# A change to a kernel

A Trainium2 kernel in raw Bass. Each change is traced through the code before it is run; then its result is given, and at the end why.

## The inputs

From the reference program:

~~~python
kernel_name = 'mk_early_fusion_d1_tok_img256_r4_0afba8'
~~~

The reference program's inputs, by name, type and shape:

~~~text
x: float32 [16, 1, 224, 224]
txt: float32 [16, 32, 64]
L0_tok_pe_w: float32 [64, 1, 4, 4]
L0_tok_pe_b: float32 [64]
L0_tok_pe_ng: float32 [64]
L0_tok_pe_nb: float32 [64]
L0_tok_n1g: float32 [2, 64]
L0_tok_n1b: float32 [2, 64]
L0_tok_qkv_w: float32 [2, 192, 64]
L0_tok_qkv_b: float32 [2, 192]
L0_tok_rpb: float32 [2, 169, 8]
L0_tok_proj_w: float32 [2, 64, 64]
L0_tok_proj_b: float32 [2, 64]
L0_tok_n2g: float32 [2, 64]
L0_tok_n2b: float32 [2, 64]
L0_tok_w1: float32 [2, 256, 64]
L0_tok_b1: float32 [2, 256]
L0_tok_w2: float32 [2, 64, 256]
L0_tok_b2: float32 [2, 64]
L0_attn_ln_g: float32 [64]
L0_attn_ln_b: float32 [64]
L0_attn_fwd_w_ih: float32 [192, 64]
L0_attn_fwd_w_hh: float32 [192, 64]
L0_attn_fwd_b_ih: float32 [192]
L0_attn_fwd_b_hh: float32 [192]
L0_attn_rev_w_ih: float32 [192, 64]
L0_attn_rev_w_hh: float32 [192, 64]
L0_attn_rev_b_ih: float32 [192]
L0_attn_rev_b_hh: float32 [192]
L0_attn_gate_w: float32 [64, 128]
L0_attn_gate_b: float32 [64]
L0_attn_out_w: float32 [64, 64]
L0_attn_out_b: float32 [64]
L0_ffn_router_w: float32 [8, 64]
L0_ffn_w1: float32 [8, 64, 64]
L0_ffn_b1: float32 [8, 64]
L0_ffn_w2: float32 [8, 64, 64]
L0_ffn_b2: float32 [8, 64]
~~~

## The kernel

This version passes the check below. Parts that the changes do not touch are left out, as marked.

~~~python
import concourse.bass as bass
from concourse import mybir
from contextlib import ExitStack
F32 = mybir.dt.float32
F16 = mybir.dt.float16
ACT = mybir.ActivationFunctionType
ALU = mybir.AluOpType
AX = mybir.AxisListType
NIMG, HB, C = 16, 8, 64
WS, GRID = 7, 56
SHIFT = WS // 2
NTOK = GRID * GRID
NTXT = 32
S = NTOK + NTXT
NW = GRID // WS
SC = WS * GRID
WT = WS * WS
NH, HD = 8, 8
KP = 64
EPS = 1e-5
LN_EXP = "natural_log_exp_and_others"
N1G, N1B, N2G, N2B, QB, KB, VB, PB, B2, B1 = range(10)
LV = 13
PEB, PEG, PENB = 2 * LV, 2 * LV + 1, 2 * LV + 2
NVEC = 2 * LV + 3
WQ, WK, WV, WP, W1, W2 = 0, 1, 2, 3, 4, 8
LW = 12
def swin(nc, patches, wts, pew, vec, rpb, amask, hmask, consts, tok1, tok2):
    with ExitStack() as ctx:
        def sb(name, shape, dt=F32):
            return ctx.enter_context(nc.sbuf_tensor(name, shape, dt))
        def bank(name):
            return ctx.enter_context(nc.psum_tensor(name, [128, 512], F32))
        def sem(name):
            return ctx.enter_context(nc.semaphore(name))
# ... lines 36 to 59 left out
        R, RP = 4, 6
# ... lines 61 to 68 left out
        G = [bank(f"G{u}") for u in (0, 1)]
        O = [bank(f"O{u}") for u in (0, 1)]
        P = [bank(f"P{u}") for u in (0, 1)]
        T = [bank(f"T{u}") for u in (0, 1)]
# ... lines 73 to 93 left out
        scores, biased, max_ready, shifted = sem("scores"), sem("biased"), sem("max_ready"), sem("shifted")
        exps, sum_ready, rcp_ready, probs = sem("exps"), sem("sum_ready"), sem("rcp_ready"), sem("probs")
        transposed, pt_kept = sem("transposed"), sem("pt_kept")
        attended, o_kept = sem("attended"), sem("o_kept")
        projected, proj_biased, res_added = sem("projected"), sem("proj_biased"), sem("res_added")
        up_done, gelu_done, down_done = sem("up_done"), sem("gelu_done"), sem("down_done")
        block = ctx.enter_context(nc.Block())
        SUM_LAG, PROB_LAG, T_LAG, AV_LAG = 2, 3, 5, 6
        NS = 2 * 16
        def steps(eng, body, between=None):
            with eng.Fori(0, NW) as s:
                with eng.Fori(0, 4) as q:
# ... lines 106 to 127 left out
        def _(sp):
            for dst, src in ((w[:].rearrange("p a b c -> p (a b c)"), wts), (pe_w[:], pew), (v[:], vec),
                             (rpb_l[:].rearrange("p a b -> p (a b)"), rpb),
                             (am[:].rearrange("p a b -> p (a b)"), amask), (hm[:], hmask),
                             (ident[:], consts[0]), (center[:], consts[1]), (mean[:], consts[2])):
                sp.dma_start(dst, src).then_inc(weights_loaded, 16)
            def ends(layer, s, q, u, wraps):
                head = (WS - SHIFT) * GRID
                base = (q * 2 + u) * NTOK
                a = base + s * SC + (SHIFT * GRID if layer else 0)
                b = base if wraps else a + head
                return (a, 0, head), (b, head, SC)
            def body(layer, s, q, wraps):
                n = layer * NS + s * 4 + q
                for u in (0, 1):
                    sp.wait_ge(x_free, n * 2 + u + 1)
                    src, dst = (patches, px[u]) if layer == 0 else (tok1, x[u])
                    for at, c0, c1 in ends(0, s, q, u, False) if layer == 0 else ends(1, s, q, u, wraps):
                        sp.dma_start(dst[:, c0:c1], src[:, bass.ds(at, c1 - c0)]).then_inc(loaded[u], 16)
                for u in (0, 1):
                    sp.wait_ge(x_free, n * 2 + u + 3)
                    out = tok1 if layer == 0 else tok2
                    for at, c0, c1 in ends(layer, s, q, u, wraps):
                        sp.dma_start(out[:, bass.ds(at, c1 - c0)], xo[u][:, c0:c1]).then_inc(stored[u], 16)
            def between(k):
                if k == 0:
                    for u in (0, 1):
                        sp.wait_ge(stored[u], 32 * NS + 1)
            steps(sp, body, between)
            for u in (0, 1):
                sp.wait_ge(stored[u], 64 * NS + 1)
        @block.tensor
        def _(pe):
# ... lines 161 to 181 left out
            def body(layer, s, q, wraps):
                n = layer * NS + s * 4 + q
                m = n * 2
                W = lambda blk: w[:, layer, blk, :]
# ... lines 186 to 193 left out
                else:
                    norm("1", m, lambda u: None)
                for u in (0, 1):
                    pe.wait_ge(normed["1"], m + u + 1)
# ... lines 198 to 237 left out
                for u in (0, 1):
                    pe.wait_ge(normed["2"], m + u + 1)
                    for c in range(4):
                        if u == 1:
                            pe.wait_ge(gelu_done, m * 4 + c + 1)
                        mm((T + P)[c][:, 0:SC], W(W1 + c), xn[u][:, 0:SC], start=True, stop=True).then_inc(up_done, 1)
                for u in (0, 1):
                    pe.wait_ge(gelu_done, (m + u) * 4 + 4)
                    for c in range(4):
                        last = mm(O[u][:, 0:SC], W(W2 + c), gh[u][:, c, :], start=c == 0, stop=c == 3)
                    last.then_inc(down_done, 1)
            steps(pe, body)
        @block.scalar
        def _(act):
            A = nc.scalar.activation
            act.wait_ge(consts_ready, 1)
            def norm(k, m):
# ... lines 255 to 257 left out
                for u in (0, 1):
                    act.wait_ge(var_ready[k], m + u + 1)
                    A(lnv[u][:], O[u][:, 0:SC], ACT.Ln, bias=eps[:]).then_inc(log_ready[k], 1)
                    act.wait_ge(log_ready[k], m + u + 1)
                    A(rs[u][:], lnv[u][:], ACT.Exp, scale=-0.5).then_inc(rstd_ready[k], 1)
            def body(layer, s, q, wraps):
                n = layer * NS + s * 4 + q
                m = n * 2
                act.preload_act_table_set(LN_EXP)
                if layer == 0:
                    norm("p", m)
                norm("1", m)
                for u in (0, 1):
                    act.wait_ge(q_done, m + u + 1)
                    for h in (0, 1):
                        r = slice(64 * h, 64 * h + 64)
                        last = A(qbd[u][r, :, 64 * h:64 * h + WT], O[u][r, 0:SC].rearrange("p (w t) -> p w t", t=WT),
                                 ACT.Identity, bias=vf[r, layer, 0:1], scale=float(HD) ** -0.5)
                    last.then_inc(q_kept, 1)
                for u in (0, 1):
                    for b in (0, 1):
                        act.wait_ge(v_done, (m + u) * 2 + b + 1)
                        src = P[b][0:KP, :].rearrange("p (w h j e d) -> p w h j e d", w=4, h=2, j=4, e=2)
                        dst = vz[u][:, 4 * b:4 * b + 4].rearrange("p w (j s) -> p w j s", j=4)
                        for e in (0, 1):
                            r = slice(64 * e, 64 * e + 64)
                            for h in (0, 1):
                                c = 64 * h + HD * e
                                last = A(dst[r, :, :, c:c + HD], src[:, :, h, :, e, :], ACT.Copy)
                        last.then_inc(v_kept, 1)
                for i in range(16 + AV_LAG):
                    if i < 16:
                        act.wait_ge(shifted, m * 8 + i + 1)
                        A(ex[i % R][:], s2[i % R][:], ACT.Exp).then_inc(exps, 1)
                    if 0 <= i - T_LAG < 16:
                        j = i - T_LAG
                        act.wait_ge(transposed, m * 8 + j + 1)
                        A(pt[j % 2][:].rearrange("p a b -> p (a b)"), T[j % 2][:], ACT.Copy).then_inc(pt_kept, 1)
                    if i >= AV_LAG and (i - AV_LAG) % 4 == 3:
                        u, b = (i - AV_LAG) // 8, (i - AV_LAG) % 8 // 4
                        act.wait_ge(attended, (m + u) * 2 + b + 1)
                        for h in (0, 1):
                            r = slice(64 * h, 64 * h + 64)
                            last = A(ot[u][r, b * 4 * WT:(b + 1) * 4 * WT].rearrange("p (w t) -> p w t", t=WT),
                                     O[b][r, :].rearrange("p (w t) -> p w t", t=128)[:, :, 64 * h:64 * h + WT], ACT.Copy)
                        last.then_inc(o_kept, 1)
                for u in (0, 1):
                    act.wait_ge(projected, m + u + 1)
                    A(lnv[u][:], G[u][:, 0:SC], ACT.Identity, bias=vf[:, layer, 3:4]).then_inc(proj_biased, 1)
                norm("2", m)
                for u in (0, 1):
                    for c in range(4):
                        act.wait_ge(up_done, (m + u) * 4 + c + 1)
                        A(gh[u][:, c, :], (T + P)[c][:, 0:SC], ACT.Gelu, bias=vf[:, layer, 4 + c:5 + c]).then_inc(gelu_done, 1)
            steps(act, body)
        @block.gpsimd
        def _(pool):
            TT = nc.gpsimd.tensor_tensor
            def body(layer, s, q, wraps):
                n = layer * NS + s * 4 + q
                m = n * 2
                for i in range(16 + PROB_LAG):
                    if i < 16:
                        pool.wait_ge(max_ready, m * 8 + i + 1)
                        TT(s2[i % R][:], s1[i % R][:], mx[i % R][:].unsqueeze(2).broadcast_to([128, NH, WT]),
                           ALU.subtract).then_inc(shifted, 1)
                    if i >= PROB_LAG:
                        j = i - PROB_LAG
                        if j >= RP:
                            pool.wait_ge(transposed, m * 8 + j - RP + 1)
                        pool.wait_ge(rcp_ready, m * 8 + j + 1)
                        TT(pn[j % RP][:, :, 0:WT], ex[j % R][:], rc[j % R][:].unsqueeze(2).broadcast_to([128, NH, WT]),
                           ALU.mult).then_inc(probs, 1)
            pool.wait_ge(consts_ready, 1)
            steps(pool, body)
        @block.vector
        def _(dve):
            V = nc.vector
# ... lines 336 to 347 left out
            for l in (0, 1):
                V.tensor_scalar(vf[:, l, 0:1], vf[:, l, 0:1], float(HD) ** -0.5, None, ALU.mult)
                V.tensor_tensor(vf[:, l, 3:4], O[l][:, 0:1], v[:, l * LV + PB:l * LV + PB + 1], ALU.add)
                V.tensor_scalar(w[:, l, WQ:WV + 1, :], w[:, l, WQ:WV + 1, :], v[:, l * LV + N1G:l * LV + N1G + 1], None, ALU.mult)
                V.tensor_scalar(w[:, l, W1:W1 + 4, :], w[:, l, W1:W1 + 4, :], v[:, l * LV + N2G:l * LV + N2G + 1], None, ALU.mult)
            for c in (0, 1):
                last = V.tensor_copy(bias[:, c, :], rpb_l[:, 0, :])
# ... lines 355 to 358 left out
            def body(layer, s, q, wraps):
                n = layer * NS + s * 4 + q
                m = n * 2
                col = lambda k: v[:, k:k + 1]
                if layer == 0:
                    for u in (0, 1):
                        dve.wait_ge(embedded, m + u + 1)
                        V.tensor_scalar(x[u][:], G[u][:, 0:SC], col(PEB), None, ALU.add).then_inc(emb_biased, 1)
                    for u in (0, 1):
                        dve.wait_ge(rstd_ready["p"], m + u + 1)
                        V.tensor_tensor(lnv[u][:], G[u][:, 0:SC], rs[u][:], ALU.mult).then_inc(pre_affine, 1)
                        dve.wait_ge(pre_affine, m + u + 1)
                        V.tensor_scalar(x[u][:], lnv[u][:], col(PEG), col(PENB), ALU.mult, ALU.add).then_inc(x_ready, 1)
                for u in (0, 1):
                    dve.wait_ge(rstd_ready["1"], m + u + 1)
                    for (a, w0, nw, c0, c1), (b, *_) in zip(windowed(G[u][:, 0:SC], layer), windowed(rs[u][:], layer)):
                        last = V.tensor_tensor(window_cols(xn[u], w0, nw, c0, c1), a, b, ALU.mult)
                    last.then_inc(normed["1"], 1)
                def blockdiag(i):
                    u, a = i // 8, i % 8
                    if a == 0:
                        dve.wait_ge(k_done, m + u + 1)
                    V.scalar_tensor_tensor(kbd[i % 2][:], G[u][:, a * WT:(a + 1) * WT].unsqueeze(1).broadcast_to([128, NH, WT]),
                                           vf[:, layer, 1:2], hm[:].unsqueeze(2).broadcast_to([128, NH, WT]),
                                           ALU.add, ALU.mult).then_inc(kbd_ready, 1)
                blockdiag(0)
                for i in range(16 + SUM_LAG):
                    if i < 15:
                        blockdiag(i + 1)
                    if i < 16:
                        dve.wait_ge(scores, m * 8 + i + 1)
                        V.tensor_tensor(s1[i % R][:].rearrange("p h k -> p (h k)"), P[i % 2][:, 0:NH * WT],
                                        bias[:, 1 if i % 8 == NW - 1 else 0, :], ALU.add).then_inc(biased, 1)
                        dve.wait_ge(biased, m * 8 + i + 1)
                        V.tensor_reduce(mx[i % R][:], s1[i % R][:], AX.X, ALU.max).then_inc(max_ready, 1)
                    if i >= SUM_LAG:
                        j = i - SUM_LAG
                        dve.wait_ge(exps, m * 8 + j + 1)
                        V.tensor_reduce(sm[j % R][:], ex[j % R][:], AX.X, ALU.add).then_inc(sum_ready, 1)
                        dve.wait_ge(sum_ready, m * 8 + j + 1)
                        V.reciprocal(rc[j % R][:], sm[j % R][:]).then_inc(rcp_ready, 1)
                for u in (0, 1):
                    dve.wait_ge(proj_biased, m + u + 1)
                    for a, w0, nw, c0, c1 in windowed(x[u][:], layer):
                        last = V.tensor_tensor(a, window_cols(lnv[u], w0, nw, c0, c1), a, ALU.add)
                    last.then_inc(res_added, 1)
                for u in (0, 1):
                    dve.wait_ge(rstd_ready["2"], m + u + 1)
                    V.tensor_tensor(xn[u][:, 0:SC], G[u][:, 0:SC], rs[u][:], ALU.mult).then_inc(normed["2"], 1)
                for u in (0, 1):
                    dve.wait_ge(down_done, m + u + 1)
                    dve.wait_ge(stored[u], n * 32 + 1)
                    V.scalar_tensor_tensor(xo[u][:], O[u][:, 0:SC], col(layer * LV + B2), x[u][:],
                                           ALU.add, ALU.add).then_inc(x_free, 1)
# ... lines 413 to 419 left out
ROW = GRID * HB
HSCALE = 4096.0
WSCALE = 256.0
T16 = 16
NBLK = S // T16
def prepare(nc, consts, tok, txt, xparts, resid):
    Q = 4
    with ExitStack() as ctx:
        def sb(name, shape, dt=F32):
            return ctx.enter_context(nc.sbuf_tensor("b_" + name, shape, dt))
        def sem(name):
            return ctx.enter_context(nc.semaphore("b_" + name))
# ... lines 432 to 434 left out
        x, sq, l1, l2, r1, r2, xs, res = (each(k) for k in ("x", "sq", "l1", "l2", "r1", "r2", "xs", "res"))
        xa, xb = each("xa", F16), each("xb", F16)
        G = [ctx.enter_context(nc.psum_tensor(f"b_G{u}", [128, 512], F32)) for u in range(Q)]
        O = [ctx.enter_context(nc.psum_tensor(f"b_O{u}", [128, 512], F32)) for u in range(Q)]
        consts_loaded, ready = sem("consts_loaded"), sem("ready")
        loaded = [sem(f"loaded{u}") for u in range(Q)]
        stored = [sem(f"stored{u}") for u in range(Q)]
        centered, squared, var_ready, logs, rstd, hi, full, norm1, done = (
            sem(k) for k in ("centered", "squared", "var_ready", "logs", "rstd", "hi", "full", "norm1", "done"))
        block = ctx.enter_context(nc.Block())
        def tiles(eng, body):
# ... lines 446 to 453 left out
        def _(sp):
            sp.dma_start(center[:], consts[1]).then_inc(consts_loaded, 16)
            sp.dma_start(mean[:], consts[2]).then_inc(consts_loaded, 16)
            rows = tok.rearrange("p (b t) -> p b t", b=HB)
            def load(tile, u, nt):
                src = rows[:, :, bass.ds(tile * GRID, nt)] if nt == GRID else txt.rearrange("p (b t) -> p b t", b=HB)
                sp.dma_start(x[u][:, 0:HB * nt].rearrange("p (b t) -> p b t", b=HB), src).then_inc(loaded[u], 16)
            def store(tile, u, nt):
                sp.wait_ge(done, tile + 1)
                at = bass.ds(tile * ROW, HB * nt)
                for dst, t in ((xparts[0], xa[u]), (xparts[1], xb[u]), (resid, res[u])):
                    sp.dma_start(dst[:, at], t[:, 0:HB * nt]).then_inc(stored[u], 16)
            for u in range(Q):
                load(u, u, GRID)
            with sp.Fori(0, GRID // Q - 1) as n:
                for u in range(Q):
                    store(n * Q + u, u, GRID)
                    load(n * Q + Q + u, u, GRID)
            for u in range(Q):
                store(GRID - Q + u, u, GRID)
                if u == 0:
                    load(GRID, 0, NTXT)
            store(GRID, 0, NTXT)
            for u in range(Q):
                sp.wait_ge(stored[u], 48 * (GRID // Q + (u == 0)) + 1)
        @block.tensor
        def _(pe):
            pe.wait_ge(consts_loaded, 32)
            def body(n, us, nt):
                m, w = n * Q, HB * nt
                for u in us:
                    pe.wait_ge(loaded[u], 16 * n + 16)
                    nc.tensor.matmul(G[u][:, 0:w], center[:], x[u][:, 0:w], start=True, stop=True).then_inc(centered, 1)
                for u in us:
                    pe.wait_ge(squared, m + u + 1)
                    nc.tensor.matmul(O[u][:, 0:w], mean[:], sq[u][:, 0:w], start=True, stop=True).then_inc(var_ready, 1)
            tiles(pe, body)
        @block.scalar
        def _(act):
            A = nc.scalar.activation
            act.wait_ge(ready, 1)
            act.preload_act_table_set(LN_EXP)
            def body(n, us, nt):
                m, w = n * Q, HB * nt
                for u in us:
                    act.wait_ge(centered, m + u + 1)
                    A(sq[u][:, 0:w], G[u][:, 0:w], ACT.Square).then_inc(squared, 1)
                for u in us:
                    act.wait_ge(var_ready, m + u + 1)
                    A(l1[u][:, 0:w], O[u][:, 0:w], ACT.Ln, bias=eps[:, 0:1])
                    A(l2[u][:, 0:w], O[u][:, 0:w], ACT.Ln, bias=eps[:, 1:2], scale=1.0 + EPS).then_inc(logs, 1)
                    act.wait_ge(logs, m + u + 1)
                    A(r1[u][:, 0:w], l1[u][:, 0:w], ACT.Exp, scale=-0.5)
                    A(r2[u][:, 0:w], l2[u][:, 0:w], ACT.Exp, scale=-0.5).then_inc(rstd, 1)
            tiles(act, body)
        @block.vector
        def _(dve):
            V = nc.vector
            V.memset(eps[:, 0:1], EPS)
            V.memset(eps[:, 1:2], EPS * EPS)
            for u in range(Q):
                V.memset(l1[u][:, 0:1], 0.0).then_inc(stored[u], 1)
            V.memset(res[0][:], 0.0).then_inc(ready, 1)
            dve.wait_ge(ready, 1)
            def body(n, us, nt):
                m = n * Q
                for u in us:
                    dve.wait_ge(rstd, m + u + 1)
                    dve.wait_ge(stored[u], n * 48 + 1)
                    c = by_image(G[u], nt)
                    V.scalar_tensor_tensor(by_token(xa[u], nt), c, HSCALE, by_image(r2[u], nt), ALU.mult, ALU.mult).then_inc(hi, 1)
                    V.scalar_tensor_tensor(by_token(xs[u], nt), c, HSCALE, by_image(r2[u], nt), ALU.mult, ALU.mult).then_inc(full, 1)
                    V.tensor_tensor(by_token(l1[u], nt), c, by_image(r1[u], nt), ALU.mult).then_inc(norm1, 1)
                    dve.wait_ge(full, m + u + 1)
                    V.tensor_tensor(xb[u][:, 0:HB * nt], xs[u][:, 0:HB * nt], xa[u][:, 0:HB * nt], ALU.subtract)
                    dve.wait_ge(norm1, m + u + 1)
                    V.tensor_tensor(by_token(res[u], nt), by_token(l1[u], nt), by_image(x[u], nt), ALU.add).then_inc(done, 1)
            tiles(dve, body)
def gru(nc, consts, wih, whh, gvec, xparts, hist):
    B, T = NIMG, T16
    with ExitStack() as ctx:
        def sb(name, shape, dt=F32):
            return ctx.enter_context(nc.sbuf_tensor("g_" + name, shape, dt))
        def sem(name):
            return ctx.enter_context(nc.semaphore("g_" + name))
# ... lines 539 to 541 left out
        ident = sb("ident", [128, 128])
        ident_s = sb("ident_s", [128, 128], F16)
        bias = sb("bias", [128, 4])
        gb = vecs[:, 1:8]
        wi_f = sb("wi_f", [128, 2, 3, C])
        wi1 = sb("wi1", [128, 2, 2, 3, C], F16)
        wi2 = sb("wi2", [128, 2, 2, 3, C], F16)
        wh1, wh2 = sb("wh1", [128, 3, 128], F16), sb("wh2", [128, 3, 128], F16)
        bias_f = sb("bias_f", [128, 4, T * B])
        bias1, bias2 = sb("bias1", [128, 4, T * B], F16), sb("bias2", [128, 4, T * B], F16)
        x = sb("x", [128, 2, 2, 2, T, HB], F16)
        h = sb("h", [128, 2, T, B])
        zero = sb("zero", [128, B], F16)
        rz, pre_n = sb("rz", [128, 2, B, 2]), sb("pre_n", [128, B, 2])
        n_, omz, zh, zn = (sb(k, [128, B]) for k in ("n", "omz", "zh", "zn"))
        one_s = sb("one_s", [128, 1])
        zh1, zh2, zn1, zn2 = (sb(k, [128, B], F16) for k in ("zh1", "zh2", "zn1", "zn2"))
        RZ = [ctx.enter_context(nc.psum_tensor(f"g_RZ{u}", [128, 2, T, B], F32)) for u in (0, 1)]
        NX = [ctx.enter_context(nc.psum_tensor(f"g_NX{u}", [128, T, B, 2], F32)) for u in (0, 1)]
        BP = ctx.enter_context(nc.psum_tensor("g_BP", [128, 512], F32))
        weights_loaded, bias_products, link, ready = sem("weights_loaded"), sem("bias_products"), sem("link"), sem("ready")
        x_loaded = [sem("x_loaded0"), sem("x_loaded1")]
        h_stored, h_ready = sem("h_stored"), sem("h_ready")
# ... lines 565 to 576 left out
        def _(sp):
            for dst, src in ((wi[:].rearrange("p a b c -> p (a b c)"), wih), (flat(wh[:]), whh), (vecs[:], gvec),
                             (ident[:], consts[0])):
                sp.dma_start(dst, src).then_inc(weights_loaded, 16)
            def load(k, u):
                for p in (0, 1):
                    sp.dma_start(flat(x[:, u, 0, p]), xparts[p][:, bass.ds(k * (T * HB), T * HB)]).then_inc(x_loaded[u], 16)
                    sp.dma_start(flat(x[:, u, 1, p]), xparts[p][:, bass.ds((NBLK - 1 - k) * (T * HB), T * HB)])\
                        .then_inc(x_loaded[u], 16)
            load(0, 0)
            load(1, 1)
            def body(i, first, last):
                for u in (0, 1):
                    k = i * 2 + u
                    sp.wait_ge(h_ready, (k + 1) * T)
                    sp.dma_start(hist[:, bass.ds(k * (T * B), T * B)], flat(h[:, u])).then_inc(h_stored, 16)
                    if not last:
                        load(k + 2, u)
            blocks(sp, body)
            sp.wait_ge(h_stored, 16 * NBLK)
        PROJ = [(g, d, half, w, p) for g in range(3) for d in (0, 1) for half in (0, 1)
                for w, p in ((wi1, 0), (wi2, 0), (wi1, 1))]
        @block.tensor
        def _(pe):
            def mm(dst, a, b, start=False):
                return nc.tensor.matmul(dst, a, b, start=start, stop=True, skip_group_check=True)
# ... lines 603 to 606 left out
            last.then_inc(bias_products, 1)
            pe.wait_ge(ready, 1)
            def set_biases(u):
                for bank, c in ((RZ[u], 0), (NX[u], 2)):
# ... lines 611 to 633 left out
            def body(i, first, last):
                for u in (0, 1):
                    k = i * 2 + u
                    more = not (last and u == 1)
                    for j in range(T):
                        s = k * T + j
                        if more and j == 0:
                            pe.wait_ge(x_loaded[1 - u], (i + 1 + u) * 64)
                            set_biases(1 - u)
                        if more and j > 0:
                            for q in range(3 * (j - 1), min(3 * j, len(PROJ))):
                                project(1 - u, q)
                        if more or j < T - 1:
                            to = (u, j + 1) if j < T - 1 else (1 - u, 0)
                            pe.wait_ge(zh1_ready, s + 1)
                            state(zh1, *to, low=False)
                            pe.wait_ge(zh2_ready, s + 1)
                            state(zh2, *to, low=True)
                            pe.wait_ge(zn1_ready, s + 1)
                            state(zn1, *to, low=False)
                            pe.wait_ge(zn2_ready, s + 1)
                            state(zn2, *to, low=True, last=True)
            blocks(pe, body)
        @block.scalar
        def _(act):
            unscale = 1.0 / (HSCALE * WSCALE)
            def body(i, first, last):
                for u in (0, 1):
                    for j in range(T):
                        s = (i * 2 + u) * T + j
                        act.wait_ge(gates_ready, s + 1)
                        nc.scalar.activation(rz[:, :, :, 1], RZ[u][:, :, j, :], ACT.Sigmoid, scale=unscale).then_inc(rz_ready, 1)
                        act.wait_ge(rz_ready, s + 1)
                        nc.scalar.activation(omz[:], rz[:, 1, :, 1], ACT.Identity, scale=-HSCALE, bias=one_s[:])
                        act.wait_ge(pre_n_ready, s + 1)
                        nc.scalar.activation(n_[:], pre_n[:, :, 1], ACT.Tanh, scale=unscale).then_inc(n_ready, 1)
            blocks(act, body)
        @block.vector
        def _(dve):
            V = nc.vector
            count = [0]
            def chain(op):
                count[0] += 1
                op.then_inc(link, 1)
                dve.wait_ge(link, count[0])
            dve.wait_ge(weights_loaded, 4 * 16)
            for t in (wi1, wi2, h, zero, bias_f, rz):
                chain(V.memset(t[:], 0.0))
            chain(V.memset(one_s[:], HSCALE))
            dve.wait_ge(bias_products, 1)
            chain(V.tensor_tensor(bias[:, 0:3], BP[:, 0:3], gb[:, 0:3], ALU.add))
            chain(V.tensor_tensor(bias[:, 0:2], bias[:, 0:2], gb[:, 3:5], ALU.add))
            chain(V.tensor_copy(bias[:, 3:4], gb[:, 5:6]))
            chain(V.tensor_scalar(bias[:], bias[:], WSCALE, None, ALU.mult))
            chain(V.tensor_scalar(ident_s[:], ident[:], HSCALE, None, ALU.mult))
            chain(V.tensor_scalar(wi_f[:], wi[:], vecs[:, 0:1], WSCALE, ALU.mult, ALU.mult))
            chain(V.tensor_scalar(wh[:], wh[:], WSCALE, None, ALU.mult))
            for half in (0, 1):
                r = slice(C * half, C * half + C)
                chain(V.tensor_copy(wi1[r, half], wi_f[r]))
                chain(V.tensor_tensor(wi2[r, half], wi_f[r], wi1[r, half], ALU.subtract))
            chain(V.tensor_copy(wh1[:], wh[:]))
            chain(V.tensor_tensor(wh2[:], wh[:], wh1[:], ALU.subtract))
            for q in (0, 1):
                chain(V.tensor_scalar(bias_f[:, q, :], bias_f[:, q, :], bias[:, q:q + 1], None, ALU.add))
            side = flat(bias_f[:, 2:4]).rearrange("p (c e) -> p c e", e=2)
            for e, q in ((0, 3), (1, 2)):
                chain(V.tensor_scalar(side[:, :, e], side[:, :, e], bias[:, q:q + 1], None, ALU.add))
            chain(V.tensor_copy(bias1[:], bias_f[:]))
            V.tensor_tensor(bias2[:], bias_f[:], bias1[:], ALU.subtract).then_inc(ready, 1)
            def body(i, first, last):
                for u in (0, 1):
                    k = i * 2 + u
                    for j in range(T):
                        s = k * T + j
                        before = h[:, u, j - 1] if j else h[:, 1 - u, T - 1]
                        dve.wait_ge(rz_ready, s + 1)
                        dve.wait_ge(nh_ready, s + 1)
                        V.tensor_tensor_scan(pre_n[:].rearrange("p b e -> p (b e)"), rz[:, 0].rearrange("p b e -> p (b e)"),
                                             NX[u][:, j].rearrange("p b e -> p (b e)"), 0.0, ALU.mult, ALU.add)\
                            .then_inc(pre_n_ready, 1)
                        if not (first and s == 0):
                            dve.wait_ge(h_ready, s)
                        V.tensor_tensor(zh1[:], rz[:, 1, :, 1], before, ALU.mult).then_inc(zh1_ready, 1)
                        V.tensor_tensor(zh[:], rz[:, 1, :, 1], before, ALU.mult).then_inc(zh_ready, 1)
                        dve.wait_ge(zh_ready, s + 1)
                        V.tensor_tensor(zh2[:], zh[:], zh1[:], ALU.subtract).then_inc(zh2_ready, 1)
                        dve.wait_ge(n_ready, s + 1)
                        V.tensor_tensor(zn1[:], n_[:], omz[:], ALU.mult).then_inc(zn1_ready, 1)
                        V.tensor_tensor(zn[:], n_[:], omz[:], ALU.mult).then_inc(zn_ready, 1)
                        dve.wait_ge(zn_ready, s + 1)
                        V.tensor_tensor(zn2[:], zn[:], zn1[:], ALU.subtract).then_inc(zn2_ready, 1)
                        if j == 0 and not first:
                            dve.wait_ge(h_stored, 16 * (k - 1))
                        V.tensor_tensor(h[:, u, j], zn[:], zh[:], ALU.add).then_inc(h_ready, 1)
            blocks(dve, body)
NE = 8
TT = 48
TC = TT * HB
CH = TC // 128
MSTEP = S // TT // 2
MV_OB, MV_GB, MV_B1 = 0, 1, 2
def mixture(nc, consts, gru_w, out_w, router, wexp, b2w, sel_c, mvec, low_c, rank_c, hist, resid, out):
    with ExitStack() as ctx:
        def sb(name, shape, dt=F32):
            return ctx.enter_context(nc.sbuf_tensor("m_" + name, shape, dt))
        def sem(name):
            return ctx.enter_context(nc.semaphore("m_" + name))
        def bank(name):
            return ctx.enter_context(nc.psum_tensor("m_" + name, [128, 512], F32))
        two = lambda name, shape: [sb(f"{name}{u}", shape) for u in (0, 1)]
        ident, center, mean = sb("ident", [128, 128]), sb("center", [128, 128]), sb("mean", [128, 128])
        gw = sb("gw", [128, 3, C])
        ow, rw, we = sb("ow", [128, 128]), sb("rw", [128, 2 * NE]), sb("we", [128, NE, 2, 128])
        bw, sel = sb("bw", [2 * NE, 128]), sb("sel", [2 * NE, NE, 128])
        mv, low, rank_at = sb("mv", [128, 10]), sb("low", [128, NE, NE]), sb("rank_at", [128, NE])
        eps = sb("eps", [128, 1])
        fr, rev = two("fr", [128, TT, NIMG]), two("rev", [128, TT, NIMG])
        res, th, p = two("res", [128, TC]), two("th", [128, TC]), two("p", [128, TC])
        h2, sq, lnv, rs = (two(k, [128, TC]) for k in ("h2", "sq", "lnv", "rs"))
        xn, base = ([two(f"{k}{i}", [128, TC]) for i in (0, 1)] for k in ("xn", "base"))
        G6 = CH * 2
        lg, lx, lexp, rank, chosen, comb = (two(k, [128, G6, NE]) for k in ("lg", "lx", "lexp", "rank", "chosen", "comb"))
        beat = two("beat", [128, G6, NE, NE])
        rk2 = two("rk2", [128, G6, NE])
        lmx, lsum, lrc = (two(k, [128, G6]) for k in ("lmx", "lsum", "lrc"))
        ct = [two(f"ct{i}", [2 * NE, TC]) for i in (0, 1)]
        hg, hm = two("hg", [128, TC]), two("hm", [128, TC])
        y = two("y", [128, TC])
        A_, B_, L, W = (bank(k) for k in "ABLW")
        U, Y = ([bank(f"{k}{u}") for u in (0, 1)] for k in "UY")
        weights_loaded, scaled, ready = sem("weights_loaded"), sem("scaled"), sem("ready")
        loaded, stored = [sem("loaded0"), sem("loaded1")], [sem("stored0"), sem("stored1")]
        names = ("aligned gate_done tanh_done gated mixed summed centered squared var_ready log_ready rstd_ready normed "
                 "based routed logits_kept max_ready less_max beat_ready beat_upper ranks_a rank_ready lexp_ready chosen_ready "
                 "kept_exp sum_ready rcp_ready comb_ready comb_t comb_kept up_done spread gelu_done weighted down_done done").split()
        on = {k: sem(k) for k in names}
        block = ctx.enter_context(nc.Block())
        SLOTS, LATER = 2 * NE + 2, 6
        def pairs(eng, body, front):
            for i in range(SLOTS):
                front(0, 0, i)
            with eng.Fori(0, (MSTEP - 1) // 2) as k:
                for par in (0, 1):
                    n = 2 * k + par
                    body(n, par, lambda i: front(n + 1, 1 - par, i))
            body(MSTEP - 1, 0, lambda i: None)
        @block.sync
        def _(sp):
            flat = lambda t: t.rearrange("p a b -> p (a b)")
            for dst, src in ((ident[:], consts[0]), (center[:], consts[1]), (mean[:], consts[2]), (flat(gw[:]), gru_w),
                             (ow[:], out_w), (rw[:], router), (we[:].rearrange("p a b c -> p (a b c)"), wexp), (bw[:], b2w),
                             (flat(sel[:]), sel_c), (mv[:], mvec), (flat(low[:]), low_c), (rank_at[:], rank_c)):
                sp.dma_start(dst, src).then_inc(weights_loaded, 16)
            def load(t, u):
                sp.dma_start(flat(fr[u][0:C]), hist[0:C, bass.ds(t * (TT * NIMG), TT * NIMG)]).then_inc(loaded[u], 16)
                sp.dma_start(flat(rev[u][C:128]), hist[C:128, bass.ds((2 * MSTEP - 1 - t) * (TT * NIMG), TT * NIMG)])\
                    .then_inc(loaded[u], 16)
                sp.dma_start(res[u][:], resid[:, bass.ds(t * TC, TC)]).then_inc(loaded[u], 16)
            def reload(n):
                for u in (0, 1):
                    sp.wait_ge(on["summed"], n * 2 + u + 1)
                    load(n * 2 + 2 + u, u)
            def store(n):
                for u in (0, 1):
                    t = n * 2 + u
                    sp.wait_ge(on["done"], t + 3)
                    sp.dma_start(out[:, bass.ds(t * TC, TC)], y[u][:]).then_inc(stored[u], 16)
            load(0, 0)
            load(1, 1)
            reload(0)
            with sp.Fori(0, MSTEP - 2) as n:
                reload(n + 1)
                store(n)
            store(MSTEP - 2)
            store(MSTEP - 1)
            for u in (0, 1):
                sp.wait_ge(stored[u], 16 * MSTEP + 1)
        @block.gpsimd
        def _(pool):
            def front(n, par, i):
                for u in (0, 1):
                    if i - LATER * u == 5:
                        pool.wait_ge(on["normed"], n * 2 + u + 1)
                        nc.gpsimd.tensor_tensor(base[par][u][:], h2[u][:], xn[par][u][:], ALU.add).then_inc(on["based"], 1)
            def body(n, par, ahead):
                for i in range(SLOTS):
                    ahead(i)
            pairs(pool, body, front)
        @block.tensor
        def _(pe):
            def mm(dst, a, b, start=True, stop=True, **k):
                return nc.tensor.matmul(dst, a, b, start=start, stop=stop, **k)
            pe.wait_ge(ready, 1)
            def front(n, par, i):
                for u in (0, 1):
                    t, k = n * 2 + u, i - LATER * u
                    if k == 0:
                        pe.wait_ge(loaded[u], n * 48 + 48)
                        pe.wait_ge(on["aligned"], t + 1)
                        if not (isinstance(t, int) and t == 0):
                            pe.wait_ge(on["normed"], t)
                        for w, bk in ((0, A_), (1, B_)):
                            for half in (0, 1):
                                last = mm(bk[C * half:C * half + C, 0:TC], gw[:, w, :], fr[u][:, :, HB * half:HB * half + HB])
                        last.then_inc(on["gate_done"], 1)
                    if k == 1:
                        pe.wait_ge(on["gated"], t + 1)
                        for half in (0, 1):
                            mm(A_[C * half:C * half + C, 0:TC], gw[:, 2, :], fr[u][:, :, HB * half:HB * half + HB])
                        mm(A_[:, 0:TC], ow[:], p[u][:], start=False, skip_group_check=True).then_inc(on["mixed"], 1)
                    if k == 2:
                        pe.wait_ge(on["summed"], t + 1)
                        mm(B_[:, 0:TC], center[:], h2[u][:]).then_inc(on["centered"], 1)
                    if k == 3:
                        pe.wait_ge(on["squared"], t + 1)
                        mm(A_[:, 0:TC], mean[:], sq[u][:]).then_inc(on["var_ready"], 1)
                    if k == 5:
                        pe.wait_ge(on["normed"], t + 1)
                        if not (isinstance(t, int) and t == 0):
                            pe.wait_ge(on["comb_kept"], t)
                        for c in range(CH):
                            last = mm(L[:, 2 * NE * c:2 * NE * (c + 1)], xn[par][u][:, 128 * c:128 * (c + 1)], rw[:])
                        last.then_inc(on["routed"], 1)
                    if k == 10:
                        pe.wait_ge(on["comb_ready"], t + 1)
                        for c in range(CH):
                            last = nc.tensor.transpose(L[0:2 * NE, 128 * c:128 * (c + 1)],
                                                       comb[u][:, 2 * c:2 * c + 2, :].rearrange("p a b -> p (a b)"), ident[:])
                        last.then_inc(on["comb_t"], 1)
            def body(n, par, ahead):
                m = n * 2
                for i in range(SLOTS):
                    if i >= 2:
                        e, u = (i - 2) // 2, i % 2
                        pe.wait_ge(on["weighted"], m * NE + i - 2 + 1)
                        last = mm(Y[u][:, 0:TC], we[:, e, 1, :], hm[u][:], start=False, stop=e == NE - 1)
                        if e == NE - 1:
                            last.then_inc(on["down_done"], 1)
                    if i < 2 * NE:
                        e, u = i // 2, i % 2
                        mm(U[u][:, 0:TC], we[:, e, 0, :], xn[par][u][:]).then_inc(on["up_done"], 1)
                        if e == 0:
                            pe.wait_ge(on["comb_kept"], m + u + 1)
                            pe.wait_ge(on["done"], m + u + 1)
                            mm(Y[u][:, 0:TC], bw[:], ct[par][u][:], stop=False)
                        if i >= 1:
                            pe.wait_ge(on["weighted"], m * NE + i)
                        mm(W[:, 0:TC], sel[:, e, :], ct[par][u][:]).then_inc(on["spread"], 1)
                    ahead(i)
            pairs(pe, body, front)
        @block.scalar
        def _(act):
            A = nc.scalar.activation
            act.wait_ge(ready, 1)
            def front(n, par, i):
                for u in (0, 1):
                    t, k = n * 2 + u, i - LATER * u
                    if k == 0:
                        act.wait_ge(loaded[u], n * 48 + 48)
                        A(fr[u][C:128], rev[u][C:128, ::-1, :], ACT.Copy).then_inc(on["aligned"], 1)
                    if k == 1:
                        act.wait_ge(on["gate_done"], t + 1)
                        A(th[u][:], A_[:, 0:TC], ACT.Tanh, scale=0.5, bias=mv[:, MV_GB:MV_GB + 1]).then_inc(on["tanh_done"], 1)
                    if k == 3:
                        act.wait_ge(on["centered"], t + 1)
                        A(sq[u][:], B_[:, 0:TC], ACT.Square).then_inc(on["squared"], 1)
                    if k == 4:
                        act.preload_act_table_set(LN_EXP)
                        act.wait_ge(on["var_ready"], t + 1)
                        A(lnv[u][:], A_[:, 0:TC], ACT.Ln, bias=eps[:]).then_inc(on["log_ready"], 1)
                        act.wait_ge(on["log_ready"], t + 1)
                        A(rs[u][:], lnv[u][:], ACT.Exp, scale=-0.5).then_inc(on["rstd_ready"], 1)
                    if k == 7:
                        act.wait_ge(on["less_max"], t + 1)
                        A(lexp[u][:], lx[u][:], ACT.Exp).then_inc(on["lexp_ready"], 1)
                    if k == 11:
                        act.wait_ge(on["comb_t"], t + 1)
                        A(ct[par][u][:], L[0:2 * NE, 0:TC], ACT.Copy).then_inc(on["comb_kept"], 1)
            def body(n, par, ahead):
                for i in range(SLOTS):
                    ahead(i)
                    if i < 2 * NE:
                        e, u = i // 2, i % 2
                        act.wait_ge(on["up_done"], n * (2 * NE) + i + 1)
                        A(hg[u][:], U[u][:, 0:TC], ACT.Gelu, bias=mv[:, MV_B1 + e:MV_B1 + e + 1]).then_inc(on["gelu_done"], 1)
            pairs(act, body, front)
        @block.vector
        def _(dve):
            V = nc.vector
            dve.wait_ge(weights_loaded, 12 * 16)
            V.memset(eps[:], EPS).then_inc(stored[0], 1)
            V.memset(lmx[0][:], 0.0).then_inc(stored[1], 1)
            V.tensor_scalar(gw[:, 0, :], gw[:, 0, :], 1.0 / HSCALE, None, ALU.mult)
            V.tensor_scalar(gw[:, 1, :], gw[:, 1, :], 0.5 / HSCALE, None, ALU.mult)
            V.tensor_scalar(gw[:, 2, :], gw[:, 2, :], 1.0 / HSCALE, None, ALU.mult)
            V.tensor_scalar(mv[:, MV_GB:MV_GB + 1], mv[:, MV_GB:MV_GB + 1], 0.5, None, ALU.mult).then_inc(on["done"], 1)
            V.memset(hg[0][:, 0:1], 0.0).then_inc(on["done"], 1)
            dve.wait_ge(on["done"], 2)
            V.memset(hg[1][:, 0:1], 0.0).then_inc(ready, 1)
            dve.wait_ge(ready, 1)
            bc = lambda t: t.unsqueeze(2).broadcast_to([128, G6, NE])
            def front(n, par, i):
                for u in (0, 1):
                    t, k = n * 2 + u, i - LATER * u
                    if k == 1:
                        dve.wait_ge(on["tanh_done"], t + 1)
                        V.scalar_tensor_tensor(p[u][:], th[u][:], 1.0, B_[:, 0:TC], ALU.add, ALU.mult).then_inc(on["gated"], 1)
                    if k == 2:
                        dve.wait_ge(on["mixed"], t + 1)
                        if not (isinstance(t, int) and t < 2):
                            dve.wait_ge(on["based"], t - 1)
                        V.scalar_tensor_tensor(h2[u][:], A_[:, 0:TC], mv[:, MV_OB:MV_OB + 1], res[u][:], ALU.add, ALU.add)\
                            .then_inc(on["summed"], 1)
                    if k == 4:
                        dve.wait_ge(on["rstd_ready"], t + 1)
                        V.tensor_tensor(xn[par][u][:], B_[:, 0:TC], rs[u][:], ALU.mult).then_inc(on["normed"], 1)
                    if k == 6:
                        dve.wait_ge(on["routed"], t + 1)
                        V.tensor_copy(lg[u][:].rearrange("p a b -> p (a b)"), L[:, 0:G6 * NE]).then_inc(on["logits_kept"], 1)
                        dve.wait_ge(on["logits_kept"], t + 1)
                        V.tensor_reduce(lmx[u][:], lg[u][:], AX.X, ALU.max).then_inc(on["max_ready"], 1)
                        dve.wait_ge(on["max_ready"], t + 1)
                        V.tensor_tensor(lx[u][:], lg[u][:], bc(lmx[u][:]), ALU.subtract).then_inc(on["less_max"], 1)
                    if k == 7:
                        V.tensor_tensor(beat[u][:], lg[u][:].unsqueeze(2).broadcast_to([128, G6, NE, NE]),
                                        lg[u][:].unsqueeze(3).broadcast_to([128, G6, NE, NE]), ALU.is_gt).then_inc(on["beat_ready"], 1)
                        dve.wait_ge(on["beat_ready"], t + 1)
                        V.tensor_tensor(beat[u][:], beat[u][:], low[:].unsqueeze(1).broadcast_to([128, G6, NE, NE]), ALU.mult)\
                            .then_inc(on["beat_upper"], 1)
                    if k == 8:
                        dve.wait_ge(on["beat_upper"], t + 1)
                        V.tensor_reduce(rank[u][:], beat[u][:], AX.X, ALU.add)
                        V.tensor_reduce(rk2[u][:], beat[u][:].rearrange("p g e j -> p g j e"), AX.X, ALU.add).then_inc(on["ranks_a"], 1)
                        dve.wait_ge(on["ranks_a"], t + 1)
                        V.tensor_tensor(rank[u][:], rank[u][:], rk2[u][:], ALU.subtract).then_inc(on["rank_ready"], 1)
                        dve.wait_ge(on["rank_ready"], t + 1)
                        V.tensor_tensor(chosen[u][:], rank[u][:], rank_at[:].unsqueeze(1).broadcast_to([128, G6, NE]), ALU.is_lt)\
                            .then_inc(on["chosen_ready"], 1)
                    if k == 9:
                        dve.wait_ge(on["lexp_ready"], t + 1)
                        dve.wait_ge(on["chosen_ready"], t + 1)
                        V.tensor_tensor(lexp[u][:], lexp[u][:], chosen[u][:], ALU.mult).then_inc(on["kept_exp"], 1)
                        dve.wait_ge(on["kept_exp"], t + 1)
                        V.tensor_reduce(lsum[u][:], lexp[u][:], AX.X, ALU.add).then_inc(on["sum_ready"], 1)
                        dve.wait_ge(on["sum_ready"], t + 1)
                        V.reciprocal(lrc[u][:], lsum[u][:]).then_inc(on["rcp_ready"], 1)
                        dve.wait_ge(on["rcp_ready"], t + 1)
                        V.tensor_tensor(comb[u][:], lexp[u][:], bc(lrc[u][:]), ALU.mult).then_inc(on["comb_ready"], 1)
            def body(n, par, ahead):
                for i in range(SLOTS):
                    ahead(i)
                    if i < 2 * NE:
                        u = i % 2
                        dve.wait_ge(on["spread"], n * (2 * NE) + i + 1)
                        dve.wait_ge(on["gelu_done"], n * (2 * NE) + i + 1)
                        V.tensor_tensor(hm[u][:], hg[u][:], W[:, 0:TC], ALU.mult).then_inc(on["weighted"], 1)
                for u in (0, 1):
                    t = n * 2 + u
                    dve.wait_ge(on["down_done"], t + 1)
                    dve.wait_ge(on["based"], t + 1)
                    dve.wait_ge(stored[u], n * 16 + 1)
                    V.tensor_tensor(y[u][:], Y[u][:, 0:TC], base[par][u][:], ALU.add).then_inc(on["done"], 1)
            pairs(dve, body, front)
def _halves(a):
    return a.reshape((2, HB) + a.shape[1:])
def _dup(a):
    import numpy as np
    return np.concatenate([a, a], 0)
def _diag(a):
    import numpy as np
    z = np.zeros((2, a.shape[0], 2, a.shape[1]), a.dtype)
    z[0, :, 0], z[1, :, 1] = a, a
    return z.reshape(2 * a.shape[0], 2 * a.shape[1])
def swin_inputs(i):
# ... lines 1009 to 1022 left out
    at = np.arange(WT)
    rel = (at[:, None] // WS - at[None] // WS + WS - 1) * (2 * WS - 1) + at[:, None] % WS - at[None] % WS + WS - 1
    part = lambda at: np.where(at < WS - SHIFT, 0, 1)
    row, col = part(at // WS), part(at % WS)
    differ = [np.zeros((WT, WT), bool), col[:, None] != col[None], row[:, None] != row[None]]
    differ.append(differ[1] | differ[2])
    def rows(t):
# ... lines 1030 to 1032 left out
    rpb = np.concatenate([rows(i["L0_tok_rpb"][l][rel].transpose(0, 2, 1)) for l in range(2)], 1)
    amask = np.concatenate([rows(np.repeat(np.where(d, f(-100), f(0))[:, None], NH, 1)) for d in differ], 1)
    heads = _dup((np.arange(C)[:, None] // HD == np.arange(NH)[None]).astype(f))
    mean = _diag(np.full((C, C), 1.0 / C, f))
    consts = np.stack([np.eye(128, dtype=f), np.eye(128, dtype=f) - mean, mean])
# ... lines 1038 to 1052 left out
def mixture_inputs(i):
# ... lines 1054 to 1058 left out
    wexp = np.concatenate([_diag(i[k][e]) for e in range(NE) for k in ("L0_ffn_w1", "L0_ffn_w2")], 1)
    sel = np.zeros((2, NE, NE, 2, C), f)
    for h in range(2):
        for e in range(NE):
            sel[h, e, e, h] = 1
    mvec = np.stack([_dup(i["L0_attn_out_b"]), _dup(i["L0_attn_gate_b"])] + [_dup(i["L0_ffn_b1"][e]) for e in range(NE)], 1)
    e = np.arange(NE)
    after = (e[None] > e[:, None]).astype(f)
    low = np.repeat(after.reshape(1, -1), 128, 0)
    rank = np.repeat((2 - e).astype(f)[None], 128, 0)
    return {"gru_w": gru_w, "out_w": _diag(ow), "router": _diag(i["L0_ffn_router_w"].T), "wexp": wexp,
            "b2w": _diag(i["L0_ffn_b2"]), "sel_c": sel.reshape(2 * NE, -1), "mvec": mvec, "low_c": low, "rank_c": rank}
def program(nc, a, out):
    dram = lambda name, cols, dt=F32: nc.dram_tensor(name, (128, cols), dt, kind="Internal").ap()
    tok1, tok2 = dram("tok1", HB * NTOK), dram("tok2", HB * NTOK)
    xparts = (dram("x_hi", HB * S, F16), dram("x_lo", HB * S, F16))
    resid, hist = dram("resid", HB * S), dram("hist", NIMG * S)
    swin(nc, a["patches"], a["wts"], a["pew"], a["vec"], a["rpb"], a["amask"], a["hmask"], a["consts"], tok1, tok2)
# ... lines 1077 to 1080 left out
def kernel(**inputs):
# ... lines 1082 to 1088 left out
    aps = {k: nc.dram_tensor(k, v.shape, mybir.dt.from_np(v.dtype), kind="ExternalInput").ap() for k, v in arrays.items()}
    out = nc.dram_tensor("out", (128, HB * S), F32, kind="ExternalOutput").ap()
# ... lines 1091 to 1094 left out
~~~

## The check

Each version is built for the chip and then run in the instruction-level simulator with its race detector on. The run must end, and the outputs must be finite and agree with the reference within bounds. A version can fail by a data race, a semaphore race, a deadlock, NaN or inf, wrong values, a read of memory that it has not written, or a refusal by the build. The simulator fills memory that was never written with NaN and refuses most reads of bytes that still belong to an earlier tile.

## Change 1, to the kernel above

~~~diff
--- before.py
+++ after.py
@@ -758,6 +758,8 @@
         rk2 = two("rk2", [128, G6, NE])
         lmx, lsum, lrc = (two(k, [128, G6]) for k in ("lmx", "lsum", "lrc"))
         ct = [two(f"ct{i}", [2 * NE, TC]) for i in (0, 1)]
+        cs = [[sb(f"cs{i}{u}", [48, TC], F16) for u in (0, 1)] for i in (0, 1)]
+        sel16 = sb("sel16", [48, NE, 128], F16)
         hg, hm = two("hg", [128, TC]), two("hm", [128, TC])
         y = two("y", [128, TC])
         A_, B_, L, W = (bank(k) for k in "ABLW")
@@ -766,7 +768,7 @@
         loaded, stored = [sem("loaded0"), sem("loaded1")], [sem("stored0"), sem("stored1")]
         names = ("aligned gate_done tanh_done gated mixed summed centered squared var_ready log_ready rstd_ready normed "
                  "based routed logits_kept max_ready less_max beat_ready beat_upper ranks_a rank_ready lexp_ready chosen_ready "
-                 "kept_exp sum_ready rcp_ready comb_ready comb_t comb_kept up_done spread gelu_done weighted down_done done").split()
+                 "kept_exp sum_ready rcp_ready comb_ready comb_t comb_kept comb_split up_done spread gelu_done weighted down_done done").split()
         on = {k: sem(k) for k in names}
         block = ctx.enter_context(nc.Block())
         SLOTS, LATER = 2 * NE + 2, 6
@@ -824,7 +826,7 @@
         def _(pe):
             def mm(dst, a, b, start=True, stop=True, **k):
                 return nc.tensor.matmul(dst, a, b, start=start, stop=stop, **k)
-            pe.wait_ge(ready, 1)
+            pe.wait_ge(ready, 3)
             def front(n, par, i):
                 for u in (0, 1):
                     t, k = n * 2 + u, i - LATER * u
@@ -879,13 +881,15 @@
                             mm(Y[u][:, 0:TC], bw[:], ct[par][u][:], stop=False)
                         if i >= 1:
                             pe.wait_ge(on["weighted"], m * NE + i)
-                        mm(W[:, 0:TC], sel[:, e, :], ct[par][u][:]).then_inc(on["spread"], 1)
+                        if e == 0:
+                            pe.wait_ge(on["comb_split"], m + u + 1)
+                        mm(W[:, 0:TC], sel16[:, e, :], cs[par][u][:]).then_inc(on["spread"], 1)
                     ahead(i)
             pairs(pe, body, front)
         @block.scalar
         def _(act):
             A = nc.scalar.activation
-            act.wait_ge(ready, 1)
+            act.wait_ge(ready, 3)
             def front(n, par, i):
                 for u in (0, 1):
                     t, k = n * 2 + u, i - LATER * u
@@ -909,7 +913,8 @@
                         A(lexp[u][:], lx[u][:], ACT.Exp).then_inc(on["lexp_ready"], 1)
                     if k == 11:
                         act.wait_ge(on["comb_t"], t + 1)
-                        A(ct[par][u][:], L[0:2 * NE, 0:TC], ACT.Copy).then_inc(on["comb_kept"], 1)
+                        A(ct[par][u][:], L[0:2 * NE, 0:TC], ACT.Copy)
+                        A(cs[par][u][0:2 * NE], L[0:2 * NE, 0:TC], ACT.Copy, scale=HSCALE).then_inc(on["comb_kept"], 1)
             def body(n, par, ahead):
                 for i in range(SLOTS):
                     ahead(i)
@@ -931,7 +936,13 @@
             V.memset(hg[0][:, 0:1], 0.0).then_inc(on["done"], 1)
             dve.wait_ge(on["done"], 2)
             V.memset(hg[1][:, 0:1], 0.0).then_inc(ready, 1)
-            dve.wait_ge(ready, 1)
+            dve.wait_ge(ready, 3)
+            for t in (cs[0] + cs[1]):
+                V.memset(t[:], 0.0)
+            V.memset(sel16[:], 0.0).then_inc(scaled, 1)
+            dve.wait_ge(scaled, 1)
+            for r in (0, 32):
+                V.tensor_scalar(sel16[r:r + 2 * NE], sel[:], 1.0 / HSCALE, None, ALU.mult).then_inc(ready, 1)
             bc = lambda t: t.unsqueeze(2).broadcast_to([128, G6, NE])
             def front(n, par, i):
                 for u in (0, 1):
@@ -980,6 +991,10 @@
                         V.reciprocal(lrc[u][:], lsum[u][:]).then_inc(on["rcp_ready"], 1)
                         dve.wait_ge(on["rcp_ready"], t + 1)
                         V.tensor_tensor(comb[u][:], lexp[u][:], bc(lrc[u][:]), ALU.mult).then_inc(on["comb_ready"], 1)
+                    if k == (12, 11)[u]:
+                        dve.wait_ge(on["comb_kept"], t + 1)
+                        V.scalar_tensor_tensor(cs[par][u][32:32 + 2 * NE], ct[par][u][:], HSCALE, cs[par][u][0:2 * NE],
+                                               ALU.mult, ALU.subtract).then_inc(on["comb_split"], 1)
             def body(n, par, ahead):
                 for i in range(SLOTS):
                     ahead(i)
~~~

### Trace

1. The hunks, in order, all inside `mixture`.
- Hunk 1 adds four SBUF tensors `cs[i][u]`, shape [48, TC] with TC = 48·8 = 384, fp16, and `sel16`, shape [48, 8, 128], fp16.
- Hunk 2 adds the semaphore `comb_split`.
- Hunk 3 raises the TensorE start wait from `ready` ≥ 1 to `ready` ≥ 3.
- Hunk 4 adds `pe.wait_ge(on["comb_split"], m + u + 1)` at e == 0 and makes the matmul into bank `W` read `sel16[:, e, :]` and `cs[par][u][:]`.
- Hunk 5 raises the ScalarE start wait to `ready` ≥ 3.
- Hunk 6 adds a scaled copy of `L[0:16, 0:384]` into `cs[par][u][0:16]` and moves the `comb_kept` increment onto it.
- Hunk 7 raises the VectorE wait to `ready` ≥ 3, then adds memsets of `cs` and `sel16`, an increment and a wait on `scaled`, and two `tensor_scalar` writes to `sel16` that each increment `ready`.
- Hunk 8 adds a VectorE `scalar_tensor_tensor` into `cs[par][u][32:48]` that waits on `comb_kept` and increments `comb_split`.

2. Who increments `ready`? In `mixture` it comes from `sem("ready")`, named `m_ready`, which is separate from `b_ready` and `g_ready`. The whole of `mixture` is printed, and it holds three increments, all in the VectorE block:
- `V.memset(hg[1][:, 0:1], 0.0).then_inc(ready, 1)`, one increment;
- `V.tensor_scalar(sel16[r:r + 2 * NE], ...).then_inc(ready, 1)` for r = 0 and r = 32, two increments.
The sync, GpSimd, TensorE and ScalarE blocks contain none. The total is 3, which matches the new thresholds as a count.

3. Can the VectorE wait be met where it stands? The order in the stream after hunk 7 is: the `hg[1]` memset, `dve.wait_ge(ready, 3)`, four `cs` memsets, the `sel16` memset, `dve.wait_ge(scaled, 1)`, the two `tensor_scalar` instructions. The value of `ready` starts at 0 and becomes 1 when the `hg[1]` memset completes. The wait needs 3. The increments that give 2 and 3 sit on instructions behind the wait in the same stream. The Trainium skill, page "PSUM — Partial Sum Buffer", states that the VectorE queue is strict FIFO, so those instructions cannot pass the wait. `ready` stays at 1 and VectorE stops at this line for good.

4. What do the other engines do meanwhile?
- TensorE stops at `pe.wait_ge(ready, 3)` with the value 1 and issues no matmul.
- ScalarE stops at `act.wait_ge(ready, 3)`.
- GpSimd stops at i = 5 of the first front, `pool.wait_ge(on["normed"], 1)`; `normed` is incremented only in the VectorE front.
- The sync engine issues 12 weight loads, `load(0, 0)` and `load(1, 1)`, then stops in `reload(0)` at `sp.wait_ge(on["summed"], 1)`; `summed` also comes only from VectorE.
All five streams are blocked and none holds a reachable increment of `ready`.

5. Does the build refuse anything before a run? Space: `cs` takes 384·2 = 768 bytes per partition, four times, 3072 bytes; `sel16` takes 8·128·2 = 2048 bytes. The growth is 5120 bytes. The existing [128, 384] fp32 tiles cost 1536 bytes each, about 30 of them, 46 KiB; `we` is 8 KiB, `fr` and `rev` 12 KiB, `ct` 6 KiB, `sel` 4 KiB. The total lies near 90 KiB, far under the limit. No PSUM bank is added, and one semaphore is added to about 43.

6. Operand legality of hunk 4. `sel16[:, e, :]` is [48, 128] and `cs[par][u][:]` is [48, 384]; both are fp16 in SBUF and start at partition 0 with contraction 48. The output `W[:, 0:TC]` is fp32, 384 columns, inside one bank, with `start=True`. The shapes agree.

7. Operand legality of hunks 6 to 8. The ScalarE copy reads PSUM partitions 0–15 and writes fp16 to SBUF partitions 0–15 with an immediate scale. The `scalar_tensor_tensor` has two SBUF inputs, `ct[par][u][:]` and `cs[par][u][0:16]`. The Trainium skill, page "VectorE: DVE Perf Modes", says the back end compares the start partitions of the SBUF inputs of this instruction and refuses when they differ; both start at partition 0, so the comparison holds and the cross-quadrant hang does not apply. The output starts at partition 32, a quadrant start. The `tensor_scalar` at r = 32 has one input at partition 0 and its output at 32–47. Whether the builder has a further check on an output that starts in another quadrant, the Trainium skill does not say; this leaves a small chance of refusal.

8. Had step 3 not blocked, who writes the new names before the first read? `cs` rows 16–31 and `sel16` rows 16–31 come from the memsets. `sel16` rows 0–15 and 32–47 are written after `dve.wait_ge(scaled, 1)`, which orders them behind the `sel16` memset. `scaled` has no other increment, so 1 is unambiguous. The `cs` memsets carry no increment of their own and precede the `sel16` memset in the FIFO; ScalarE and TensorE touch `cs` only after `ready` ≥ 3.

9. The `comb_split` counts. With k = i − 6u, u = 0 fires at k = 12, i = 12, and u = 1 at k = 11, i = 17, the last of SLOTS = 18 slots. The increments come in order t = 2n, 2n+1. First front: values 1 and 2; TensorE in body 0 waits for m + u + 1 = 1 and 2. Middle, n = 16: waits 33 and 34, given by front 16. MSTEP = 3168 // 48 // 2 = 33, last body n = 32: waits 65 and 66, and 33 fronts give 66. ScalarE raises `comb_kept` at i = 11 and i = 17, before its own body work in that slot, so the VectorE wait at i = 12 and i = 17 forms no cycle.

10. Reuse of `cs[par][u]`. Front n+1 writes parity 1 − par, last read by the `W` matmuls of body n−1. ScalarE writes it after `comb_t` ≥ t+1, raised by a transpose that TensorE issues in body n, after those matmuls. The same PSUM page states that matmuls start and complete in program order, which covers the earlier reads. The `ct` copy has lost its own increment and relies on the `cs` copy behind it on ScalarE. Values: `comb` ≤ 1 times 4096 fits fp16, 1/4096 is exact, and high plus low part rebuilds `ct`.

11. `program` is partly left out, including the call of `mixture`; the earlier phases are unchanged by the diff.

12. Weighing. The self-wait of step 3 is certain on every schedule and arises in the VectorE prologue, before any new access to `cs` or `sel16` executes, so no race or value fault from steps 8 to 10 can be met first. Only a refusal at build, the open point of step 7, could come earlier, and no printed line shows one. The forecast is a deadlock at `dve.wait_ge(ready, 3)` with `ready` stuck at 1.

Verdict before the run: it deadlocks (chance of passing: 1 in 100).

### Result

The version deadlocked.

~~~text
DeadlockException: Deadlock detected!
simulate(): machine quiescent with 19 timeline(s) still parked — deadlock:
  core 0 I-8207: parked on SemWait { wait: SyncWait { sync_type: semaphore, id: 205, ant_name: Some("m_summed"), wait_mode: sem_ge_imm, wait_value: Some(1), wait_reg: None }, receive_overhead_ns: 0 }
  core 0 I-8308: parked on SemWait { wait: SyncWait { sync_type: semaphore, id: 211, ant_name: Some("m_normed"), wait_mode: sem_ge_imm, wait_value: Some(1), wait_reg: None }, receive_overhead_ns: 35 }
  core 0 I-8348: parked on SemWait { wait: SyncWait { sync_type: semaphore, id: 195, ant_name: Some("m_ready"), wait_mode: sem_ge_imm, wait_value: Some(3), wait_reg: None }, receive_overhead_ns: 12 }
  core 0 I-8860: parked on SemWait { wait: SyncWait { sync_type: semaphore, id: 195, ant_name: Some("m_ready"), wait_mode: sem_ge_imm, wait_value: Some(3), wait_reg: None }, receive_overhead_ns: 4 }
  core 0 I-9166: parked on SemWait { wait: SyncWait { sync_type: semaphore, id: 195, ant_name: Some("m_ready"), wait_mode: sem_ge_imm, wait_value: Some(3), wait_reg: None }, receive_overhead_ns: 7 }
[cut]
~~~

## Trying a fix

Step 3 of the trace found this fault: the VectorE wait for `m_ready` at 3 precedes the two `tensor_scalar` increments it counts. The three printed lines parked on `m_ready` with wait_value 3 fit steps 3 and 4; `m_summed` and `m_normed` are the dependent waits. The message is cut.

~~~diff
--- before.py
+++ after.py
@@ -937,5 +937,4 @@
             dve.wait_ge(on["done"], 2)
             V.memset(hg[1][:, 0:1], 0.0).then_inc(ready, 1)
-            dve.wait_ge(ready, 3)
             for t in (cs[0] + cs[1]):
                 V.memset(t[:], 0.0)
@@ -944,4 +943,5 @@
             for r in (0, 32):
                 V.tensor_scalar(sel16[r:r + 2 * NE], sel[:], 1.0 / HSCALE, None, ALU.mult).then_inc(ready, 1)
+            dve.wait_ge(ready, 3)
             bc = lambda t: t.unsqueeze(2).broadcast_to([128, G6, NE])
             def front(n, par, i):
~~~

All three increments now precede the VectorE wait, so `ready` reaches 3 and ScalarE and TensorE start after the prologue. The `sel16` overwrites still wait on `scaled`, and the new memsets read nothing. Space and increment totals stay unchanged. The split path now runs for the first time: its scaled fp16 copy, 48-row matmul and `comb_split` counts could hide a second fault. Its orders and values recount well, so a pass is likely. Chance of passing: 90 in 100.

The patched version passed the check.

The run confirms that `ready` reaches 3 and that the split path builds and agrees with the reference; no chip ran the patched version. The patch cures the fault and keeps the whole change. On VectorE its moved wait adds no order that later work lacks, since the first `tanh_done` already depends on ScalarE's wait for 3. The `comb_split` order and the `sel16` scaling were tested only together. No other printed place needs mending.

## Why change 1 failed

The deciding rule is that of step 3: a wait holds the instructions behind it in its own stream, so it can count only increments placed before it or on other engines. Before the change, the VectorE wait asked for 1, which the `hg[1]` memset ahead of it supplied.

A chip would hang too (not run); the Trainium skill, page "Debugging Trainium Hangs", names unsatisfiable semaphore waits as a cause of hangs.

The trace in hindsight. Step 3 decided it, and step 4 named the waits that the message shows parked.

Step 1 miscounts the hunks: the diff has seven, not eight, since its hunks 4 and 5 are the single hunk at `@@ -879,13 +881,15 @@`; the changes it lists are right. Step 5 is false in one figure and loose in another. "about 30 of them, 46 KiB": the [128, 384] fp32 tiles number 28 (6 + 8 + 8 + 4 + 2), 43008 bytes, 42 KiB. "added to about 43": `mixture` before the change has 42 semaphores (35 named plus 7), 43 after it. Neither affects the outcome.

The doubt of step 7 is settled for the builder: outputs starting at partition 32 were accepted. Step 10 is loose where it says that high plus low part rebuilds `ct`: the low part is itself rounded to fp16, so the sum can differ from the fp32 value in its last bits. Steps 8 to 10 named no second fault; the patched version keeps those lines and passes, which clears them in the simulator only. Step 11 noted the left-out call of `mixture`; nothing rested on it.

To carry over. When a change adds increments to a start-up semaphore and raises its thresholds, count for each raised wait only the increments that can happen before it. The engine that produces the increments cannot wait for those that stand later in its own stream.
